# A change to a kernel

A Trainium2 kernel in raw Bass. Each change is traced through the code before it is run; then its result is given, and at the end why.

## The inputs

From the reference program:

~~~python
kernel_name = 'mk_seq_postln_d2_jaxref_r8_f2ff04'
~~~

The reference program's inputs, by name, type and shape:

~~~text
L0_attn_x: float32 [2, 1024, 128]
L0_attn_Wq: float32 [128, 128]
L0_attn_bq: float32 [128]
L0_attn_Wk: float32 [128, 128]
L0_attn_bk: float32 [128]
L0_attn_Wv: float32 [128, 1024]
L0_attn_bv: float32 [1024]
L0_attn_gamma: float32 [128]
L0_attn_beta: float32 [128]
L0_ffn_w1_w: float32 [512, 128]
L0_ffn_w1_s: float32 [512]
L0_ffn_w2_w: float32 [512, 128]
L0_ffn_w2_s: float32 [512]
L0_ffn_h1_w: float32 [512, 512]
L0_ffn_h1_s: float32 [512]
L0_ffn_h2_w: float32 [512, 512]
L0_ffn_h2_s: float32 [512]
L0_ffn_w3_w: float32 [128, 512]
L0_ffn_w3_s: float32 [128]
L1_attn_Wq: float32 [128, 128]
L1_attn_Wk: float32 [128, 128]
L1_attn_Wv: float32 [128, 128]
L1_attn_conv_q: float32 [128, 4]
L1_attn_conv_k: float32 [128, 4]
L1_attn_conv_v: float32 [128, 4]
L1_attn_Wb: float32 [128, 4]
L1_attn_fir_short: float32 [4, 32, 3]
L1_attn_fir_long: float32 [4, 32, 31]
L1_attn_Wg: float32 [128, 4]
L1_attn_bg: float32 [4]
L1_attn_Wl: float32 [128, 12]
L1_attn_bl: float32 [12]
L1_attn_log_temp: float32 [4]
L1_attn_rms_w: float32 [32]
L1_attn_Wo: float32 [128, 128]
L1_ffn_k0: bool [256, 512]
L1_ffn_k1: bool [512, 512]
L1_ffn_k2: bool [512, 128]
L1_ffn_s0: float32 []
L1_ffn_s1: float32 []
L1_ffn_s2: float32 []
~~~

## The kernel

This version passes the check below. Parts that the changes do not touch are left out, as marked.

~~~python
import concourse.bass as bass
from concourse import mybir
from contextlib import ExitStack
F32, F32R, BF16, U8 = mybir.dt.float32, mybir.dt.float32r, mybir.dt.bfloat16, mybir.dt.uint8
ALU = mybir.AluOpType
ACT = mybir.ActivationFunctionType
AX = mybir.AxisListType
P = 128
D = 128
B, S = 2, 1024
NT = B * S // P
GT = 512
GROUPS = B * S // GT
H0 = 8
NH = B * H0
DK0 = D // H0
SCORE_SCALE = float(DK0) ** -0.5
FH = 512
FB = FH // P
LN_EPS = 1e-5
C = 32
CONV, FIRS, FIRL = 4, 3, 31
# ... lines 23 to 29 left out
def split3(engine, link, parts, src, rest, done):
    link(engine.tensor_copy(parts[:, 0], src[:]))
    link(engine.tensor_tensor(rest[:, 0], src[:], parts[:, 0], ALU.subtract))
    link(engine.tensor_copy(parts[:, 1], rest[:, 0]))
    link(engine.tensor_tensor(rest[:, 1], rest[:, 0], parts[:, 1], ALU.subtract))
# ... lines 35 to 42 stand in the diff
    def sb(name, shape, dt=F32):
        return ctx.enter_context(nc.sbuf_tensor(name, shape, dt))
    early = ExitStack()
    early_sems = []
    def sem(name):
        early_sems.append(early.enter_context(nc.semaphore(name)))
        return early_sems[-1]
    ps = ctx.enter_context(nc.psum_tensor("ps", [P, 8, 512], F32))
    X = sb("X", [P, NT, D])
    ident, ident_bf = sb("ident", [P, P]), sb("ident_bf", [P, P], BF16)
    neg_half = sb("neg_half", [P, 16])
    st6, mv, rs = sb("st6", [P, GROUPS, 4, 6]), sb("mv", [P, GROUPS, 4, 2]), sb("rs", [P, GROUPS, 4])
    xn = sb("xn", [P, 2, 4, P])
    eps_l2, eps_rms = sb("eps_l2", [P, 1]), sb("eps_rms", [P, 1])
    wqkv, wgates = sb("wqkv", [P, 3, P]), sb("wgates", [P, 20])
    prep = sb("prep", [P, 4 * P * CONV])
    tap_rows = prep[:, 0:3 * P * CONV].rearrange("p (i c) -> p i c", i=3)
    wc_full = prep[:, 3 * P * CONV:].rearrange("p (k c) -> p k c", k=CONV)
    bc = prep[:].rearrange("p (b c n e) -> p b c n e", b=B, c=4, n=8)
    wc_hi, wc_lo = sb("wc_hi", [P, 3, CONV, P], F32R), sb("wc_lo", [P, 3, CONV, P], F32R)
    gate_bias, temp = sb("gate_bias", [P, 16]), sb("temp", [P, 4])
    head_ones, eye32 = sb("head_ones", [P, P]), sb("eye32", [P, C])
    low_mask, up_mask = sb("low_mask", [P, C]), sb("up_mask", [P, C])
    w4_in, wc_full_ready, wc_ready = sem("w4_in"), sem("wc_full_ready"), sem("wc_ready")
# ... lines 67 to 71 left out
    W1, W2, WH1, WH2, W3 = 0, FH, 2 * FH, 2 * FH + FB * FH, 2 * FH + 2 * FB * FH
    WCOLS = W3 + FB * D
    w_raw = sbw("w_raw", [P, WCOLS])
    w_hi, w_lo = sbw("w_hi", [P, WCOLS], F32R), sbw("w_lo", [P, WCOLS], F32R)
    ffn_scale = sbw("ffn_scale", [P, 4, FB])
    w3s = sbw("w3s", [P, 1])
    w_in, w_split = sem("ffn_w_in"), sem("ffn_w_split")
    W_LOADS = 10
    sub = ExitStack()
    def sb(name, shape, dt=F32):
        return sub.enter_context(nc.sbuf_tensor(name, shape, dt))
# ... lines 83 to 113 stand in the diff
        shift_split, shift_in = sem("shift_split"), sem("shift_in")
# ... lines 115 to 127 stand in the diff
            for h in range(NH):
                if shift_step(h) == step:
                    ring["shift", h] = len(ring)
                for t in range(8):
                    if score_step(h, t) == step:
                        ring["score", h, t, 0] = len(ring)
                        ring["score", h, t, 1] = len(ring)
        ring_order = sorted(ring, key=ring.get)
        @block.sync
        def _(sp):
# ... lines 138 to 197 stand in the diff
                    for dst, name, n in ((gate_bias[:, 0:4], "bg", 4), (gate_bias[:, 4:16], "bl", 12), (temp[:], "log_temp", 4)):
                        sp.dma_start(dst, dr["L1_attn_" + name].rearrange("(o n) -> o n", o=1).broadcast_to([P, n])).then_inc(w4_in, 16)
# ... lines 200 to 212 stand in the diff
                    act.wait_ge(v_psum, g - 1)
# ... lines 214 to 229 stand in the diff
                    h = unit[1]
                    if h >= 2:
                        act.wait_ge(shift_in, 64 * (h - 1))
                    nc.scalar.copy(shift_sb[:, h % 2, :], ps[0:16, RINGB + i % RING, 0:P]).then_inc(ring_done, 1)
                else:
                    _, h, t, half = unit
                    n = 8 * h + t
                    if n >= PROBS and half == 0:
                        act.wait_ge(pv_done, n - PROBS + 1)
                    nc.scalar.activation(prob[:, n % PROBS, GT * half:GT * half + GT], ps[:, RINGB + i % RING, :], ACT.Exp,
                                         scale=SCORE_SCALE).then_inc(ring_done, 1)
        @block.gpsimd
        def _(pool):
            link = Chain(pool, pool_step)
            link(nc.gpsimd.memset(ident[:], 0.0))
            nc.gpsimd.affine_select(out=ident[:], in_=ident[:], compare_op=ALU.not_equal, fill=1.0, base=0,
# ... lines 246 to 261 stand in the diff
                pool.wait_ge(max_done, 8 * (h + 1))
                if h >= 2:
                    pool.wait_ge(ring_psum, ring["shift", h - 2] + 1)
# ... lines 265 to 267 left out
            def finish_head(h):
                pool.wait_ge(folded_ready, 2 * h + 2)
                f = folded[:, h % 2]
                link(nc.gpsimd.tensor_tensor(att[:], f[:, :, 0:DK0], rsum[:].rearrange("p (m o) -> p m o", o=1).broadcast_to([P, 8, DK0]), ALU.mult))
                tile = X[:, h, :]
                nc.gpsimd.tensor_tensor(tile, tile, att[:].rearrange("p m e -> p (m e)"), ALU.add).then_inc(out_added, 1)
            def split_weights(i):
                cols = slice(512 * i, 512 * i + 512)
                nc.gpsimd.tensor_copy(w_hi[:, cols], w_raw[:, cols]).then_inc(w_split, 1)
                pool.wait_ge(w_split, 2 * i + 1)
                nc.gpsimd.tensor_tensor(w_lo[:, cols], w_raw[:, cols], w_hi[:, cols].bitcast(F32), ALU.subtract).then_inc(w_split, 1)
            def convolve_weights(i):
                pool.wait_ge(w4_in, 16 * W4_LOADS)
                if i:
                    pool.wait_ge(wc_ready, 2 * i)
                taps = tap_rows[:, i, :].rearrange("p (c k) -> p k c", k=CONV)
                for k in range(CONV):
                    last = nc.gpsimd.tensor_tensor(wc_full[:, k, :], wqkv[:, i, :], taps[:, k, :], ALU.mult)
                last.then_inc(wc_full_ready, 1)
                pool.wait_ge(wc_full_ready, i + 1)
                nc.gpsimd.tensor_copy(wc_hi[:, i], wc_full).then_inc(wc_ready, 1)
                pool.wait_ge(wc_ready, 2 * i + 1)
                nc.gpsimd.tensor_tensor(wc_lo[:, i], wc_full, wc_hi[:, i].bitcast(F32), ALU.subtract).then_inc(wc_ready, 1)
            def make_masks():
# ... lines 292 to 294 left out
                for h in range(4):
                    q = slice(32 * h, 32 * h + 32)
                    link(nc.gpsimd.memset(head_ones[q, q], 1.0))
                    link(nc.gpsimd.tensor_copy(eye32[q, :], ident[q, q]))
# ... lines 299 to 301 left out
                                                 pattern=[[1, C]], channel_multiplier=-1))
            WSPLITS = WCOLS // 512
            for h in range(NH):
# ... lines 305 to 318 stand in the diff
        @block.vector
        def _(dve):
            link = Chain(dve, dve_step)
            def stats(g):
                dve.wait_ge(x_in[g], 16)
                for n in range(4):
                    last = nc.vector.bn_stats(st6[:, g, n, :], X[:, 4 * g + n, :])
# ... lines 326 to 332 stand in the diff
                    dve.wait_ge(xnT_psum, g - 1)
                for n in range(4):
# ... lines 335 to 375 stand in the diff
                if k == 0 and h >= 2:
                    dve.wait_ge(shift_split, h - 1)
                pair = ps[:, MAXB + 2 * (s % 2):MAXB + 2 * (s % 2) + 2, :].rearrange("p c t -> p (c t)")
                nc.vector.tensor_reduce(nmx[:, h % 2, k:k + 1], pair, AX.X, ALU.max, negate=True).then_inc(max_done, 1)
            def fold(h):
# ... lines 381 to 384 left out
                nc.vector.transpose(f.rearrange("p m e -> p (m e)"), ps[:, PVB, 0:256]).then_inc(folded_ready, 1)
                dve.wait_ge(folded_ready, 2 * h + 1)
                if h >= 1:
                    dve.wait_ge(out_added, h)
                nc.vector.reciprocal(rsum[:], f[:, :, DK0]).then_inc(folded_ready, 1)
# ... lines 390 to 401 stand in the diff
                    pe.wait_ge(xnT_ready, g)
# ... lines 403 to 425 stand in the diff
                    pe.wait_ge(stack_in[p], 64 * (h // STACKS + 1))
                if s >= 2:
                    pe.wait_ge(max_done, s - 1)
                bank = MAXB + 2 * (s % 2)
                nc.tensor.matmul(ps[:, bank, :], qst[0:48, p, P * k:P * k + P], kst[0:48, p, 0:GT], start=True, stop=True)
                nc.tensor.matmul(ps[:, bank + 1, :], qst[64:112, p, P * k:P * k + P], kst[64:112, p, GT:S],
                                 start=True, stop=True).then_inc(max_psum, 1)
            def shift_to_rows(h):
# ... lines 434 to 437 left out
                nc.tensor.transpose(ps[0:16, RINGB + i % RING, 0:P], nsplit[:, h % 2, :].bitcast(F32), ident[:]).then_inc(ring_psum, 1)
            def scores(h, t):
                p = h % STACKS
                if h == 0 and t == 0:
                    pe.wait_ge(ones_in, 2 * 16)
                if t == 0:
                    pe.wait_ge(shift_in, 64 * (h + 1))
                for half in range(2):
                    i, r = ring["score", h, t, half], 64 * half
                    if i >= RING:
                        pe.wait_ge(ring_done, i - RING + 1)
                    nc.tensor.matmul(ps[:, RINGB + i % RING, :], kst[r:r + 50, p, P * t:P * t + P], qst[r:r + 50, p, GT * half:GT * half + GT],
                                     start=True, stop=True).then_inc(ring_psum, 1)
            def pv(h, t):
# ... lines 452 to 458 stand in the diff
                for j in range(4):
                    last = nc.tensor.matmul(ps[32 * j:32 * j + 32, PVB, 0:256], vp[:, h, t, :], prob[:, n % PROBS, 256 * j:256 * j + 256],
                                            start=(t == 0), stop=(t == 7), skip_group_check=True)
                last.then_inc(pv_done, 1)
            for step in range(LAST + 1):
                for h in range(NH):
# ... lines 465 to 476 stand in the diff
                    for t in range(8):
                        if pv_step(h, t) == step:
                            pv(h, t)
# ... lines 480 to 484 left out
    hf = sb3("hf", [P, FB, GT])
    h_hi, h_lo = sb3("h_hi", [P, 2, FB, GT], F32R), sb3("h_lo", [P, 2, FB, GT], F32R)
    y_feat = sb3("y_feat", [P, GT])
    mv2, st62, rs2 = sb3("mv2", [P, GROUPS, 4, 2]), sb3("st62", [P, GROUPS, 4, 6]), sb3("rs2", [P, GROUPS, 4])
    with nc.Block() as block:
        stats_ready, rstd_ready, x1_ready = sem("ln1_stats"), sem("ln1_rstd"), sem("x1_ready")
        stats2_ready, rstd2_ready, x2_ready = sem("ln2_stats"), sem("ln2_rstd"), sem("x2_ready")
        xT_psum, xT_hi, xT_lo = sem("x1T_psum"), sem("x1T_hi"), sem("x1T_lo")
        gate_psum, up_psum = sem("gate_psum"), sem("up_psum")
        silu_done, h_ready = sem("silu_done"), sem("h_ready")
        hid_psum, gelu_done = sem("hid_psum"), sem("gelu_done")
        hi_ready, lo_ready = sem("h_hi_ready"), sem("h_lo_ready")
        y_psum, y_scaled, yT_psum, y_added = sem("y_psum"), sem("y_scaled"), sem("yT_psum"), sem("y_added")
        dve_step, pool_step = sem("dve_step3"), sem("pool_step3")
        @block.scalar
        def _(act):
            def transposed(g):
                act.wait_ge(xT_psum, g + 1)
                nc.scalar.copy(xt_hi[:], ps[:, 1, :]).then_inc(xT_hi, 1)
            def silus(g):
                for o in range(FB):
# ... lines 506 to 508 left out
                    nc.scalar.activation(hf[:, o, :], ps[:, o, :], ACT.Silu, scale=ffn_scale[:, 0, o:o + 1]).then_inc(silu_done, 1)
            transposed(0)
            silus(0)
            for g in range(GROUPS):
                for layer in (1, 2):
                    for o in range(FB):
                        act.wait_ge(hid_psum, 8 * g + 4 * (layer - 1) + o + 1)
                        act.wait_ge(lo_ready, 12 * g + 4 * (layer - 1) + o + 1)
                        nc.scalar.activation(hf[:, o, :], ps[:, 4 * (layer - 1) + o, :], ACT.Gelu,
                                             scale=ffn_scale[:, 1 + layer, o:o + 1]).then_inc(gelu_done, 1)
# ... lines 519 to 525 left out
                nc.scalar.activation(y_feat[:], ps[:, 7, :], ACT.Copy, scale=w3s[:, 0:1]).then_inc(y_scaled, 1)
        @block.gpsimd
        def _(pool):
            link = Chain(pool, pool_step)
            def rstd(g, stats, rstd_sem, mvt, rst):
                pool.wait_ge(stats, g + 1)
                link(nc.gpsimd.tensor_scalar(rst[:, g, :], mvt[:, g, :, 1], LN_EPS, None, ALU.add))
# ... lines 533 to 546 left out
        def _(dve):
# ... lines 548 to 580 left out
            for g in range(GROUPS):
# ... lines 582 to 593 left out
                nc.vector.tensor_tensor(x4, x4, ps[:, 6, :], ALU.add).then_inc(y_added, 1)
# ... lines 595 to 601 left out
        def _(pe):
# ... lines 603 to 609 left out
            def transposes(g):
                pe.wait_ge(x1_ready, g + 1)
                if g >= 1:
                    pe.wait_ge(gelu_done, 8 * g - 6)
                for n in range(4):
                    last = nc.tensor.transpose(ps[:, 1, P * n:P * n + P], X[:, 4 * g + n, :], ident[:])
                last.then_inc(xT_psum, 1)
            xT = xt_hi[:], xt_lo[:]
            def gate(g):
                pe.wait_ge(xT_hi, g + 1)
                pe.wait_ge(xT_lo, g + 1)
                for o in range(FB):
                    if g >= 1:
                        pe.wait_ge(gelu_done, 8 * g - 8 + o + 1)
                    product(ps[:, o, :], weights(W1 + P * o, P), xT, True, True).then_inc(gate_psum, 1)
            def up(g, blocks):
                for o in blocks:
                    if g >= 1 and o >= 2:
                        pe.wait_ge(y_added, g)
                    product(ps[:, 4 + o, :], weights(W2 + P * o, P), xT, True, True).then_inc(up_psum, 1)
            def hidden(g, layer, w0):
                src = (layer - 1) % 2
# ... lines 632 to 666 left out
    with nc.Block() as block:
        @block.gpsimd
        def _(pool):
# ... lines 670 to 672 left out
        def _(sp):
# ... lines 674 to 676 left out
        def _(act):
# ... lines 678 to 680 left out
        def _(dve):
# ... lines 682 to 684 left out
    def sem(name):
        return ctx.enter_context(nc.semaphore(name))
# ... lines 687 to 733 left out
    def rows(ap, g):
# ... lines 735 to 737 left out
    def heads(ap):
# ... lines 739 to 742 left out
    with nc.Block() as block:
# ... lines 744 to 765 left out
        oT_psum, oT_ready, y_psum, stats_ready, rstd_ready, x3_ready = (
# ... lines 767 to 769 left out
        def _(sp):
            sp.dma_start(fir_s[:], dr["L1_attn_fir_short"].rearrange("h c k -> (h c) k")).then_inc(rest_in, 16)
            sp.dma_start(fir_l[:], dr["L1_attn_fir_long"].rearrange("h c k -> (h c) k")).then_inc(rest_in, 16)
            sp.dma_start(wo1[:], dr["L1_attn_Wo"]).then_inc(rest_in, 16)
            for h in range(4):
                sp.dma_start(rmsw[32 * h:32 * h + 32, :], dr["L1_attn_rms_w"].rearrange("(p o) -> p o", o=1)).then_inc(rest_in, 16)
            sp.dma_start(k0[:], dr["L1_ffn_k0"].rearrange("(a p) n -> p a n", p=P)).then_inc(signs_in, 16)
            sp.dma_start(k1[:], dr["L1_ffn_k1"].rearrange("(a p) n -> p a n", p=P)).then_inc(signs_in, 16)
            sp.dma_start(k2[:], dr["L1_ffn_k2"].rearrange("(a p) n -> p a n", p=P)).then_inc(signs_in, 16)
            for i in range(3):
                sp.dma_start(s_in[:, i:i + 1], dr[f"L1_ffn_s{i}"].rearrange("(o n) -> o n", o=1).broadcast_to([P, 1])).then_inc(signs_in, 16)
# ... lines 781 to 806 left out
        def times_beta(engine, eng, g):
            for i, ready, done in ((0, vtok_ready, vb_ready), (1, ktok_ready, kb_ready)):
                eng.wait_ge(ready, g + 1)
                for n in range(4):
                    t = 4 * g + n
                    src = vtok[:, t, :].rearrange("p (h e) -> p h e", h=4) if i == 0 else ka[:, t, :, 0, :]
                    last = engine.tensor_tensor(vk[:, t, :, i, :], src,
                                                gates[:, t, 0:4].rearrange("p (h o) -> p h o", o=1).broadcast_to([P, 4, C]), ALU.mult)
                last.then_inc(done, 1)
# ... lines 816 to 823 left out
        def _(dve):
            link = Chain(dve, dve_step)
            def split_x(g):
                dve.wait_ge(xhi_ready, g + 1)
                cols = slice(CONV - 1 + GT * (g % 2), CONV - 1 + GT * (g % 2) + GT)
                nc.vector.tensor_tensor(x_lo[:, g // 2, cols], ps[:, 0, :], x_hi[:, g // 2, cols].bitcast(F32), ALU.subtract).then_inc(xlo_ready, 1)
# ... lines 830 to 839 left out
            def gate_logits(g):
# ... lines 841 to 843 left out
                bias = gate_bias[:].rearrange("p (o e) -> p o e", o=1)
# ... lines 845 to 909 left out
            def transitions(b):
                view = "p (n a e) -> p n a e"
                dve.wait_ge(mg_psum, b + 1)
                for c in range(4):
                    src = ps[:, c, :].rearrange(view, n=8, a=2)
# ... lines 915 to 917 left out
                for c in range(4):
                    src = ps[:, c, :].rearrange(view, n=8, a=2)
# ... lines 920 to 928 left out
            def local(g, i):
# ... lines 930 to 938 left out
                nc.vector.tensor_tensor(heads(tmp), heads(ps[:, 2 + i, :]), per_head(mixw[:, n4, 1 + i:12:3]), ALU.mult).then_inc(local_used, 1)
            def blend_global(i):
                g = FINAL[i]
                dve.wait_ge(o_psum, 1)
                nc.vector.tensor_tensor(heads(blend[:, g, :]), ps[:, 4:8, P * g:P * g + P].rearrange("p h (n e) -> p n h e", e=C), per_head(gates[:, 4 * g:4 * g + 4, 4:8]), ALU.mult).then_inc(dve_step, 1)
# ... lines 944 to 946 left out
                nc.vector.tensor_tensor(blend[:, g, :], blend[:, g, :], vtok[:, 4 * g:4 * g + 4, :].rearrange("p n d -> p (n d)"), ALU.add).then_inc(blended, 1)
            def sum_squares(i):
                g = FINAL[i]
                dve.wait_ge(osq_ready, i + 1)
                nc.vector.tensor_reduce(oss[:, g, :], osq[:, i % 2, :].rearrange("p (a e) -> p a e", e=C), AX.X, ALU.add).then_inc(oss_ready, 1)
            def scale_o(i):
# ... lines 953 to 955 left out
                nc.vector.tensor_tensor(b3, b3, ors[:, g, :].rearrange("p (a o) -> p a o", o=1).broadcast_to([P, 16, C]), ALU.mult).then_inc(o_scaled, 1)
            def residual(i):
# ... lines 958 to 966 left out
                last.then_inc(stats_ready, 1)
# ... lines 968 to 976 left out
            dve.wait_ge(short_done, B)
# ... lines 978 to 997 left out
        def _(pool):
# ... lines 999 to 1016 left out
            for b in range(B):
                pool.wait_ge(silu_done, 6 * b + 6)
                for t in range(FIRS):
                    pool.wait_ge(ss_psum, 2 * GROUPS)
                    src = vpad[:, b, FIRL - FIRS + t:FIRL - FIRS + t + S]
# ... lines 1022 to 1041 left out
            for i, g in enumerate(FINAL):
# ... lines 1043 to 1046 left out
                nc.gpsimd.tensor_tensor(v4, v4, tapped[:, GT:2 * GT], ALU.add).then_inc(local_ready, 1)
            def rstd(i):
                g = FINAL[i]
                pool.wait_ge(stats_ready, i + 1)
# ... lines 1051 to 1055 left out
        def _(act):
            nc.scalar.activation(temp[:], temp[:], ACT.Exp, scale=-1.0).then_inc(temp_exp, 1)
            act.wait_ge(padded, 1)
            def load_x(g):
# ... lines 1060 to 1062 left out
                nc.scalar.copy(xf[:], ps[:, 0, :]).then_inc(xf_ready, 1)
                cols = slice(CONV - 1 + GT * (g % 2), CONV - 1 + GT * (g % 2) + GT)
                nc.scalar.copy(x_hi[:, g // 2, cols], ps[:, 0, :]).then_inc(xhi_ready, 1)
            def norms(g, i):
# ... lines 1067 to 1069 left out
                nc.scalar.activation(rn[:, i, :], ps[:, (3, 2)[i], :], ACT.Ln, bias=eps_l2[:, 0:1]).then_inc(ln_done, 1)
                act.wait_ge(ln_done, 2 * g + i + 1)
                nc.scalar.activation(rn[:, i, :], rn[:, i, :], ACT.Exp, scale=-0.5).then_inc(rn_ready, 1)
            def vtok_copy(g):
                act.wait_ge(vtok_psum, g + 1)
                nc.scalar.copy(vtok[:, 4 * g:4 * g + 4, :].rearrange("p n d -> p (n d)"), ps[:, 0, :]).then_inc(vtok_ready, 1)
            def ktok_copy(g):
                act.wait_ge(ktok_psum, g + 1)
                nc.scalar.copy(ka[:, 4 * g:4 * g + 4, :, 0, :], heads(ps[:, 0, :])).then_inc(ktok_ready, 1)
            load_x(0)
            for g in range(GROUPS):
                for i in range(3):
                    act.wait_ge(conv_psum, 3 * g + i + 1)
                    dst = (rows(ks, g), rows(qs, g), v_rows(g))[i]
                    nc.scalar.activation(dst, ps[:, (1, 2, 1)[i], :], ACT.Silu).then_inc(silu_done, 1)
# ... lines 1085 to 1098 left out
            for g in range(GROUPS):
                act.wait_ge(fir_psum, g + 1)
                nc.scalar.copy(long_[:, g // 2, GT * (g % 2):GT * (g % 2) + GT], ps[:, g, :]).then_inc(fir_begun, 1)
# ... lines 1102 to 1137 left out
        def _(pe):
            def transposes(g):
                if g >= 3:
                    pe.wait_ge(ktok_ready, g - 2)
                for n in range(4):
                    last = nc.tensor.transpose(ps[:, 0, P * n:P * n + P], X[:, 4 * g + n, :], ident[:])
                last.then_inc(xT_psum, 1)
            def conv(g, i):
# ... lines 1146 to 1152 left out
                for t in range(CONV):
                    cols = slice(GT * (g % 2) + t, GT * (g % 2) + t + GT)
# ... lines 1155 to 1361 left out
    with nc.Block() as block:
# ... lines 1363 to 1367 left out
        stats_ready, rstd_ready, out_ready, stored = sem("ln4_stats"), sem("ln4_rstd"), sem("out_ready"), sem("stored")
        dve_step, pool_step = sem("dve_step5"), sem("pool_step5")
        @block.sync
        def _(sp):
# ... lines 1372 to 1377 left out
        def _(act):
# ... lines 1379 to 1401 left out
        def _(pool):
# ... lines 1403 to 1418 left out
        def _(dve):
# ... lines 1420 to 1458 left out
        def _(pe):
            def transposes(g):
                if g >= 1:
                    pe.wait_ge(relu_done, 8 * g - 6)
                for n in range(4):
                    last = nc.tensor.transpose(ps[:, 1, P * n:P * n + P], X[:, 4 * g + n, :], ident[:])
                last.then_inc(xT_psum, 1)
# ... lines 1466 to 1506 left out
def kernel(**inputs):
# ... lines 1508 to 1524 left out
    dr = {n: nc.dram_tensor(n, a.shape, _mybir.dt.from_np(a.dtype), kind="ExternalInput").ap() for n, a in arrays.items()}
# ... lines 1526 to 1529 left out
~~~

## The check

Each version is built for the chip and then run in the instruction-level simulator with its race detector on. The run must end, and the outputs must be finite and agree with the reference within bounds. A version can fail by a data race, a semaphore race, a deadlock, NaN or inf, wrong values, a read of memory that it has not written, or a refusal by the build. The simulator fills memory that was never written with NaN and refuses most reads of bytes that still belong to an earlier tile. The race detector takes semaphore waits and drains, with what follows from them, as order. Queue order serves between TensorE's matmuls and transposes, except in the row-tile case below; on another engine it does not order a compute instruction's write after an earlier compute instruction's read, whatever the distance. It also counts as data races, when nothing orders them, two engines on one PSUM bank and 32-partition quadrant, reads included; two matmuls from different row tiles of one tiling mode into one bank and quadrant; and two Pool instructions in which different Q7 cores both read or both write the same 16 partitions, the cores being counted from each operand's start partition. A wait on an engine's compute instruction covers its earlier compute instructions. Most reads of SBUF or PSUM bytes last written under another tensor's name are refused, padding included.

## Change 1, to the kernel above

~~~diff
--- before.py
+++ after.py
@@ -35,8 +35,8 @@
     engine.tensor_copy(parts[:, 2], rest[:, 1]).then_inc(done, 1)
 def build(nc, dr, out_dram):
     x_dram = dr["L0_attn_x"]
-    q_scratch = nc.dram_tensor("q_scratch", (3, B, P, S), F32, kind="Internal").ap()
-    k_scratch = nc.dram_tensor("k_scratch", (3, B, P, S), F32, kind="Internal").ap()
+    q_scratch = nc.dram_tensor("q_scratch", (B, P, 3, S), F32, kind="Internal").ap()
+    k_scratch = nc.dram_tensor("k_scratch", (B, P, 3, S), F32, kind="Internal").ap()
     with ExitStack() as ctx:
         program(nc, dr, out_dram, x_dram, q_scratch, k_scratch, ctx)
 def program(nc, dr, out_dram, x_dram, q_scratch, k_scratch, ctx):
@@ -83,31 +83,33 @@
     STACKS = 4
     PROBS = 6
     RING = 3
-    LAG = 5
+    LAG = 8
     PV_LAG = 2
     MAXB, RINGB, PVB = 0, 4, 7
     wq, wk = sb("wq", [P, P]), sb("wk", [P, P])
     bq, bk, gam, bet = sb("bq", [P, 1]), sb("bk", [P, 1]), sb("gam", [P, 1]), sb("bet", [P, 1])
-    wv_sum, bv_sum = sb("wv_sum", [P, P]), sb("bv_sum", [P, P])
+    wv_sum, bv_sum = sb("wv_sum", [P, P]), sb("bv_sum", [1, P])
     xnT = sb("xnT", [P, 2, GT])
     qsp, ksp = sb("qsp", [P, 2, 2, GT], F32R), sb("ksp", [P, 2, 2, GT], F32R)
     vp = sb("vp", [P, NH, 8, 32])
     qst, kst = sb("qst", [P, STACKS, S], F32R), sb("kst", [P, STACKS, S], F32R)
     prob = sb("prob", [P, PROBS, S])
-    wv, bv_rows, ones_row = prob[:, 0, :], prob[:, 1, :], prob[0:2, 2, :]
+    wv, bv_row, ones_row = prob[:, 0, :], prob[0:1, 1, :], prob[0:2, 2, :]
     nmx = sb("nmx", [P, 2, 8])
     nsplit = sb("nsplit", [P, 2, 16], F32R)
     shift_sb = sb("shift_sb", [16, 2, P], F32R)
     folded = sb("folded", [P, 2, 8, 32])
+    one = sb("one", [1, P])
     rsum, att = sb("rsum", [P, 8]), sb("att", [P, 8, DK0])
     with nc.Block() as block:
         x_in = [sem(f"x_in{g}") for g in range(GROUPS)]
-        weights_in, v_weights_in = sem("weights_in"), sem("v_weights_in")
+        ln_weights_in, qk_weights_in, v_weights_in = sem("ln_weights_in"), sem("qk_weights_in"), sem("v_weights_in")
         ident_ready, ones_set, ones_in = sem("ident_ready"), sem("ones_set"), sem("ones_in")
         stats_ready, rstd_ready, xn_ready = sem("stats_ready"), sem("rstd_ready"), sem("xn_ready")
         xnT_psum, xnT_ready, wv_summed = sem("xnT_psum"), sem("xnT_ready"), sem("wv_summed")
         q_psum, k_psum, v_psum = sem("q_psum"), sem("k_psum"), sem("v_psum")
         q_hi, k_hi, q_lo, k_lo, v_ready = sem("q_hi"), sem("k_hi"), sem("q_lo"), sem("k_lo"), sem("v_ready")
+        first_rows_stored = sem("first_rows_stored")
         splits_stored = [sem(f"splits_stored{g}") for g in range(GROUPS)]
         stack_in = [sem(f"stack_in{p}") for p in range(STACKS)]
         max_psum, max_done = sem("max_psum"), sem("max_done")
@@ -115,13 +117,15 @@
         ring_psum, ring_done = sem("ring_psum"), sem("ring_done")
         pv_done, folded_ready, out_divided, out_added = sem("pv_done"), sem("folded_ready"), sem("out_divided"), sem("out_added")
         dve_step, pool_step = sem("dve_step1"), sem("pool_step1")
-        T_BANK, Q_BANK, K_BANK, V_BANK = 4, 5, 6, 7
+        T_BANK, V_BANK = 4, 7
+        Q_BANK, K_BANK = (0, 2, 5, 5), (1, 3, 6, 6)
+        EARLY = 2 * DK0
         def score_step(h, t):
             return 8 * (h + 1) + LAG + t
         def pv_step(h, t):
             return score_step(h, max(t, 1)) + PV_LAG
         def shift_step(h):
-            return 8 * (h + 1) + 1
+            return 8 * (h + 1) + 2
         LAST = pv_step(NH - 1, 7) + 1
         ring = {}
         for step in range(LAST + 1):
@@ -138,60 +142,67 @@
             xg = x_dram.rearrange("(n p) d -> p n d", p=P)
             for g in range(GROUPS):
                 sp.dma_start(X[:, 4 * g:4 * g + 4, :], xg[:, 4 * g:4 * g + 4, :]).then_inc(x_in[g], 16)
-            def store_splits(g):
+            def store_rows(g, rows, done):
                 b, cols = g // 2, slice(GT * (g % 2), GT * (g % 2) + GT)
-                q_rows = q_scratch[:, b, :, cols].rearrange("a p t -> p a t")
-                k_rows = k_scratch[:, b, :, cols].rearrange("a p t -> p a t")
+                q_rows, k_rows = q_scratch[b, rows, :, cols], k_scratch[b, rows, :, cols]
                 sp.wait_ge(q_lo, g + 1)
-                sp.dma_start(q_rows[:, 0:2], qsp[:, g % 2].bitcast(F32)).then_inc(splits_stored[g], 16)
-                sp.dma_start(q_rows[:, 2:3], qsp[:, g % 2, 0:1].bitcast(F32)).then_inc(splits_stored[g], 16)
+                sp.dma_start(q_rows[:, 0:2], qsp[rows, g % 2].bitcast(F32)).then_inc(done, 16)
+                sp.dma_start(q_rows[:, 2:3], qsp[rows, g % 2, 0:1].bitcast(F32)).then_inc(done, 16)
                 sp.wait_ge(k_lo, g + 1)
-                sp.dma_start(k_rows[:, 1:3], ksp[:, g % 2].bitcast(F32)).then_inc(splits_stored[g], 16)
-                sp.dma_start(k_rows[:, 0:1], ksp[:, g % 2, 0:1].bitcast(F32)).then_inc(splits_stored[g], 16)
+                sp.dma_start(k_rows[:, 1:3], ksp[rows, g % 2].bitcast(F32)).then_inc(done, 16)
+                sp.dma_start(k_rows[:, 0:1], ksp[rows, g % 2, 0:1].bitcast(F32)).then_inc(done, 16)
             def load_stacks(h):
                 b, p = h // 8, h % STACKS
                 rows = slice(DK0 * (h % 8), DK0 * (h % 8) + DK0)
-                if h % 8 == 0:
+                if h == 0:
+                    sp.wait_ge(first_rows_stored, 2 * 4 * 16)
+                if h == 2 or h == 8:
                     sp.wait_ge(splits_stored[2 * b], 4 * 16)
                     sp.wait_ge(splits_stored[2 * b + 1], 4 * 16)
                 if h >= STACKS:
                     sp.wait_ge(ring_psum, ring["score", h - STACKS, 7, 1] + 1)
                 for r in (0, 64):
-                    sp.dma_start(qst[r:r + 48, p, :].bitcast(F32), q_scratch[:, b, rows, :]).then_inc(stack_in[p], 16)
-                    sp.dma_start(kst[r:r + 48, p, :].bitcast(F32), k_scratch[:, b, rows, :]).then_inc(stack_in[p], 16)
+                    sp.dma_start(qst[r:r + 48, p, :].bitcast(F32), q_scratch[b, rows].rearrange("e a t -> (e a) t")).then_inc(stack_in[p], 16)
+                    sp.dma_start(kst[r:r + 48, p, :].bitcast(F32), k_scratch[b, rows].rearrange("e a t -> (e a) t")).then_inc(stack_in[p], 16)
             def load_shift(h):
                 sp.wait_ge(ring_done, ring["shift", h] + 1)
                 for r in (48, 112):
-                    for j in range(2):
-                        sp.dma_start(qst[r + j:r + j + 1, h % STACKS, :].bitcast(F32),
-                                     shift_sb[8 * j:8 * j + 8, h % 2, :].bitcast(F32)).then_inc(shift_in, 16)
+                    sp.dma_start(qst[r:r + 2, h % STACKS, :].bitcast(F32), shift_sb[:, h % 2, :].bitcast(F32)).then_inc(shift_in, 16)
+            sp.dma_start(wv, dr["L0_attn_Wv"]).then_inc(v_weights_in, 16)
+            sp.dma_start(bv_row, dr["L0_attn_bv"].rearrange("(o n) -> o n", o=1)).then_inc(v_weights_in, 16)
             sp.wait_ge(ones_set, 1)
             for r in (48, 112):
                 sp.dma_start(kst[r:r + 2, :, :].bitcast(F32), ones_row.rearrange("p (o t) -> p o t", o=1).broadcast_to([2, STACKS, S])).then_inc(ones_in, 16)
-            store_splits(0)
-            store_splits(1)
+            early_rows, other_rows, all_rows = slice(0, EARLY), slice(EARLY, P), slice(0, P)
+            store_rows(0, early_rows, first_rows_stored)
+            store_rows(1, early_rows, first_rows_stored)
             load_stacks(0)
-            store_splits(2)
+            store_rows(0, other_rows, splits_stored[0])
+            store_rows(1, other_rows, splits_stored[1])
             load_stacks(1)
-            store_splits(3)
             load_stacks(2)
-            for o, name in ((W1, "w1"), (W2, "w2")):
-                sp.dma_start(w_raw[:, o:o + FH], dr[f"L0_ffn_{name}_w"]).then_inc(w_in, 16)
-            for o, name, n in ((WH1, "h1", FH), (WH2, "h2", FH), (W3, "w3", D)):
-                sp.dma_start(w_raw[:, o:o + FB * n].rearrange("p (k n) -> p k n", k=FB),
-                             dr[f"L0_ffn_{name}_w"].rearrange("(k p) n -> p k n", p=P)).then_inc(w_in, 16)
-            for i, name in enumerate(("w1", "w2", "h1", "h2")):
-                sp.dma_start(ffn_scale[:, i, :], dr[f"L0_ffn_{name}_s"]).then_inc(w_in, 16)
-            sp.dma_start(w3s[:], dr["L0_ffn_w3_s"].rearrange("(p o) -> p o", o=1)).then_inc(w_in, 16)
+            store_rows(2, all_rows, splits_stored[2])
+            store_rows(3, all_rows, splits_stored[3])
+            def load_ffn_weights():
+                for o, name in ((W1, "w1"), (W2, "w2")):
+                    sp.dma_start(w_raw[:, o:o + FH], dr[f"L0_ffn_{name}_w"]).then_inc(w_in, 16)
+                for o, name, n in ((WH1, "h1", FH), (WH2, "h2", FH), (W3, "w3", D)):
+                    sp.dma_start(w_raw[:, o:o + FB * n].rearrange("p (k n) -> p k n", k=FB),
+                                 dr[f"L0_ffn_{name}_w"].rearrange("(k p) n -> p k n", p=P)).then_inc(w_in, 16)
+                for i, name in enumerate(("w1", "w2", "h1", "h2")):
+                    sp.dma_start(ffn_scale[:, i, :], dr[f"L0_ffn_{name}_s"]).then_inc(w_in, 16)
+                sp.dma_start(w3s[:], dr["L0_ffn_w3_s"].rearrange("(p o) -> p o", o=1)).then_inc(w_in, 16)
             for h in range(NH):
                 load_shift(h)
                 if h + 3 < NH:
                     load_stacks(h + 3)
-                if h == 0:
+                if h == 1:
+                    load_ffn_weights()
+                if h == 3:
                     for i, n in enumerate(CONVS):
                         sp.dma_start(wqkv[:, i, :], dr[f"L1_attn_W{n}"]).then_inc(w4_in, 16)
                         sp.dma_start(tap_rows[:, i, :], dr[f"L1_attn_conv_{n}"].rearrange("(o c) k -> o (c k)", o=1).broadcast_to([P, P * CONV])).then_inc(w4_in, 16)
-                if h == 1:
+                if h == 4:
                     sp.dma_start(wgates[:, 0:4], dr["L1_attn_Wb"]).then_inc(w4_in, 16)
                     sp.dma_start(wgates[:, 4:8], dr["L1_attn_Wg"]).then_inc(w4_in, 16)
                     sp.dma_start(wgates[:, 8:20], dr["L1_attn_Wl"]).then_inc(w4_in, 16)
@@ -200,13 +211,11 @@
         @block.scalar
         def _(act):
             for dst, src in ((gam, "gamma"), (bet, "beta"), (bq, "bq"), (bk, "bk")):
-                act.dma_start(dst[:], dr["L0_attn_" + src].rearrange("(p o) -> p o", o=1)).then_inc(weights_in, 16)
+                act.dma_start(dst[:], dr["L0_attn_" + src].rearrange("(p o) -> p o", o=1)).then_inc(ln_weights_in, 16)
             for dst, src in ((wq, "Wq"), (wk, "Wk")):
-                act.dma_start(dst[:], dr["L0_attn_" + src]).then_inc(weights_in, 16)
-            act.dma_start(wv, dr["L0_attn_Wv"]).then_inc(v_weights_in, 16)
-            act.dma_start(bv_rows, dr["L0_attn_bv"].rearrange("(o n) -> o n", o=1).broadcast_to([P, H0 * D])).then_inc(v_weights_in, 16)
+                act.dma_start(dst[:], dr["L0_attn_" + src]).then_inc(qk_weights_in, 16)
             nc.scalar.preload_act_table_set("exp_and_others")
-            act.wait_ge(weights_in, 6 * 16)
+            act.wait_ge(ln_weights_in, 4 * 16)
             def load_xnT(g):
                 act.wait_ge(xnT_psum, g + 1)
                 if g >= 2:
@@ -214,16 +223,36 @@
                 nc.scalar.activation(xnT[:, g % 2, :].rearrange("p (j m r) -> p j m r", j=2, m=8),
                                      ps[:, T_BANK, :].rearrange("p (j r m) -> p j m r", j=2, m=8),
                                      ACT.Identity, scale=gam[:, 0:1], bias=bet[:, 0:1]).then_inc(xnT_ready, 1)
-            load_xnT(0)
-            for g in range(GROUPS):
+            def leading_q(g):
                 if g >= 2:
                     act.wait_ge(splits_stored[g - 2], 4 * 16)
+                    act.wait_ge(first_rows_stored, 2 * 4 * 16)
                 act.wait_ge(q_psum, g + 1)
-                nc.scalar.activation(qsp[:, g % 2, 0, :], ps[:, Q_BANK, :], ACT.Identity, bias=bq[:, 0:1]).then_inc(q_hi, 1)
+                nc.scalar.activation(qsp[:, g % 2, 0, :], ps[:, Q_BANK[g], :], ACT.Identity, bias=bq[:, 0:1]).then_inc(q_hi, 1)
+            def leading_k(g):
                 act.wait_ge(k_psum, g + 1)
-                nc.scalar.activation(ksp[:, g % 2, 0, :], ps[:, K_BANK, :], ACT.Identity, bias=bk[:, 0:1]).then_inc(k_hi, 1)
-                if g + 1 < GROUPS:
-                    load_xnT(g + 1)
+                nc.scalar.activation(ksp[:, g % 2, 0, :], ps[:, K_BANK[g], :], ACT.Identity, bias=bk[:, 0:1]).then_inc(k_hi, 1)
+            def values(g):
+                b, half = g // 2, g % 2
+                act.wait_ge(v_psum, g + 1)
+                nc.scalar.copy(vp[:, 8 * b:8 * b + 8, 4 * half:4 * half + 4, 0:DK0],
+                               ps[:, V_BANK, :].rearrange("p (t h e) -> p h t e", t=4, e=DK0)).then_inc(v_ready, 1)
+            load_xnT(0)
+            leading_q(0)
+            load_xnT(1)
+            leading_k(0)
+            leading_q(1)
+            leading_k(1)
+            values(0)
+            load_xnT(2)
+            values(1)
+            load_xnT(3)
+            leading_q(2)
+            leading_k(2)
+            values(2)
+            leading_q(3)
+            leading_k(3)
+            values(3)
             for i, unit in enumerate(ring_order):
                 act.wait_ge(ring_psum, i + 1)
                 if unit[0] == "shift":
@@ -246,16 +275,22 @@
                                     pattern=[[-1, P]], channel_multiplier=1).then_inc(ident_ready, 1)
             nc.gpsimd.memset(ones_row, 1.0).then_inc(ones_set, 1)
             link(nc.gpsimd.memset(neg_half[:], -0.5))
+            nc.gpsimd.memset(one[:], 1.0).then_inc(ones_set, 1)
             def rstd(g):
                 pool.wait_ge(stats_ready, g + 1)
-                link(nc.gpsimd.tensor_scalar(rs[:, g, :], mv[:, g, :, 1], LN_EPS, None, ALU.add))
                 nc.gpsimd.tensor_tensor(rs[:, g, :], rs[:, g, :], neg_half[:, 0:4], ALU.pow).then_inc(rstd_ready, 1)
             rstd(0)
             rstd(1)
+            pool.wait_ge(v_weights_in, 2 * 16)
+            for src, dst in ((wv, wv_sum), (bv_row, bv_sum)):
+                n8 = src.rearrange("p (n e) -> p n e", e=H0)
+                link(nc.gpsimd.tensor_tensor(n8[:, :, 0:4], n8[:, :, 0:4], n8[:, :, 4:8], ALU.add))
+                link(nc.gpsimd.tensor_tensor(n8[:, :, 0:2], n8[:, :, 0:2], n8[:, :, 2:4], ALU.add))
+                nc.gpsimd.tensor_tensor(dst[:].rearrange("p (n o) -> p n o", o=1), n8[:, :, 0:1], n8[:, :, 1:2], ALU.add).then_inc(wv_summed, 1)
             rstd(2)
             rstd(3)
             link(nc.gpsimd.memset(vp[:, :, :, 17:32], 0.0))
-            nc.gpsimd.memset(vp[:, :, :, 16:17], 1.0).then_inc(ones_set, 1)
+            nc.gpsimd.memset(vp[:, :, :, DK0:DK0 + 1], 1.0).then_inc(ones_set, 1)
             link(nc.gpsimd.memset(eps_l2[:], 1e-6))
             link(nc.gpsimd.memset(eps_rms[:], LN_EPS))
             def split_shift(h):
@@ -305,14 +340,14 @@
                 split_shift(h)
                 if h >= 2:
                     finish_head(h - 2)
-                if 1 <= h < 7:
-                    if h == 1:
+                if 4 <= h < 10:
+                    if h == 4:
                         pool.wait_ge(w_in, 16 * W_LOADS)
-                    for i in range(2 * h - 2, min(2 * h, WSPLITS)):
+                    for i in range(2 * h - 8, min(2 * h - 6, WSPLITS)):
                         split_weights(i)
-                if 7 <= h < 10:
-                    convolve_weights(h - 7)
-                if h == 10:
+                if 10 <= h < 13:
+                    convolve_weights(h - 10)
+                if h == 13:
                     make_masks()
             finish_head(NH - 2)
             finish_head(NH - 1)
@@ -326,7 +361,8 @@
                 link(last)
                 for n in range(4):
                     last = nc.vector.bn_aggr(mv[:, g, n, :], st6[:, g, n, :])
-                last.then_inc(stats_ready, 1)
+                link(last)
+                nc.vector.tensor_scalar(rs[:, g, :], mv[:, g, :, 1], LN_EPS, None, ALU.add).then_inc(stats_ready, 1)
             def normalise(g):
                 dve.wait_ge(rstd_ready, g + 1)
                 if g >= 2:
@@ -335,41 +371,29 @@
                     last = nc.vector.tensor_scalar(xn[:, g % 2, n, :], X[:, 4 * g + n, :], mv[:, g, n, 0:1],
                                                    rs[:, g, n:n + 1], ALU.subtract, ALU.mult)
                 last.then_inc(xn_ready, 1)
-            def left_over(g):
+            def rest_q(g):
                 dve.wait_ge(q_hi, g + 1)
-                nc.vector.scalar_tensor_tensor(qsp[:, g % 2, 1, :], ps[:, Q_BANK, :], bq[:, 0:1], qsp[:, g % 2, 0, :].bitcast(F32),
+                nc.vector.scalar_tensor_tensor(qsp[:, g % 2, 1, :], ps[:, Q_BANK[g], :], bq[:, 0:1], qsp[:, g % 2, 0, :].bitcast(F32),
                                                ALU.add, ALU.subtract).then_inc(q_lo, 1)
+            def rest_k(g):
                 dve.wait_ge(k_hi, g + 1)
-                nc.vector.scalar_tensor_tensor(ksp[:, g % 2, 1, :], ps[:, K_BANK, :], bk[:, 0:1], ksp[:, g % 2, 0, :].bitcast(F32),
+                nc.vector.scalar_tensor_tensor(ksp[:, g % 2, 1, :], ps[:, K_BANK[g], :], bk[:, 0:1], ksp[:, g % 2, 0, :].bitcast(F32),
                                                ALU.add, ALU.subtract).then_inc(k_lo, 1)
-            def values(g):
-                b, half = g // 2, g % 2
-                dve.wait_ge(v_psum, g + 1)
-                heads = vp[:, 8 * b:8 * b + 8, 4 * half:4 * half + 4, 0:16].rearrange("p h t e -> p t h e")
-                for t in range(4):
-                    last = nc.vector.tensor_tensor(heads[:, t], ps[:, V_BANK, 128 * t:128 * t + 128].rearrange("p (h e) -> p h e", e=16),
-                                                   bv_sum[:].rearrange("p (h e) -> p h e", e=16), ALU.add)
-                last.then_inc(v_ready, 1)
+            dve.wait_ge(ln_weights_in, 4 * 16)
             stats(0)
             stats(1)
             normalise(0)
-            dve.wait_ge(v_weights_in, 2 * 16)
-            nc.vector.tensor_reduce(wv_sum[:], wv.rearrange("p (n e) -> p n e", e=H0), AX.X, ALU.add).then_inc(wv_summed, 1)
             normalise(1)
-            nc.vector.tensor_reduce(bv_sum[:], bv_rows.rearrange("p (n e) -> p n e", e=H0), AX.X, ALU.add).then_inc(wv_summed, 1)
             stats(2)
-            left_over(0)
+            rest_q(0)
+            rest_k(0)
             stats(3)
+            rest_q(1)
+            rest_k(1)
             normalise(2)
-            dve.wait_ge(wv_summed, 2)
-            values(0)
-            left_over(1)
             normalise(3)
-            values(1)
-            left_over(2)
-            values(2)
-            left_over(3)
-            values(3)
+            rest_q(2)
+            rest_k(2)
             def row_max(h, k):
                 s = 8 * h + k
                 dve.wait_ge(max_psum, s + 1)
@@ -390,12 +414,18 @@
             for step in range(LAST + 2):
                 if step < 8 * NH:
                     row_max(step // 8, step % 8)
+                if step == 3:
+                    rest_q(3)
+                    rest_k(3)
                 for h in range(NH):
                     if pv_step(h, 7) == step:
                         fold(h)
         @block.tensor
         def _(pe):
             pe.wait_ge(ident_ready, 1)
+            def warm(columns, count):
+                for _ in range(count):
+                    nc.tensor.matmul(ps[:, V_BANK, 0:P], columns, ident[:], start=True, stop=True)
             def transposes(g):
                 pe.wait_ge(xn_ready, g + 1)
                 if g >= 1:
@@ -403,23 +433,42 @@
                 for n in range(4):
                     last = nc.tensor.transpose(ps[:, T_BANK, P * n:P * n + P], xn[:, g % 2, n, :], ident[:])
                 last.then_inc(xnT_psum, 1)
+            def project_q(g):
+                if g == 0:
+                    pe.wait_ge(qk_weights_in, 2 * 16)
+                pe.wait_ge(xnT_ready, g + 1)
+                if g == 3:
+                    pe.wait_ge(q_lo, g)
+                nc.tensor.matmul(ps[:, Q_BANK[g], :], wq[:], xnT[:, g % 2, :], start=True, stop=True).then_inc(q_psum, 1)
+            def project_k(g):
+                if g == 3:
+                    pe.wait_ge(k_lo, g)
+                nc.tensor.matmul(ps[:, K_BANK[g], :], wk[:], xnT[:, g % 2, :], start=True, stop=True).then_inc(k_psum, 1)
+            def project_v(g):
+                if g == 0:
+                    pe.wait_ge(wv_summed, 2)
+                    pe.wait_ge(ones_set, 2)
+                else:
+                    pe.wait_ge(v_ready, g)
+                for n in range(4):
+                    out = ps[:, V_BANK, P * n:P * n + P]
+                    nc.tensor.matmul(out, xnT[:, g % 2, P * n:P * n + P], wv_sum[:], start=True, stop=False)
+                    last = nc.tensor.matmul(out, one[:], bv_sum[:], start=False, stop=True)
+                last.then_inc(v_psum, 1)
+            warm(ident[:], 12)
             transposes(0)
-            for g in range(GROUPS):
-                pe.wait_ge(xnT_ready, g + 1)
-                if g >= 1:
-                    pe.wait_ge(q_lo, g)
-                nc.tensor.matmul(ps[:, Q_BANK, :], wq[:], xnT[:, g % 2, :], start=True, stop=True).then_inc(q_psum, 1)
-                if g >= 1:
-                    pe.wait_ge(k_lo, g)
-                nc.tensor.matmul(ps[:, K_BANK, :], wk[:], xnT[:, g % 2, :], start=True, stop=True).then_inc(k_psum, 1)
-                if g + 1 < GROUPS:
-                    transposes(g + 1)
-                pe.wait_ge(wv_summed, 2)
-                if g >= 1:
-                    pe.wait_ge(v_ready, g)
-                for n in range(4):
-                    last = nc.tensor.matmul(ps[:, V_BANK, P * n:P * n + P], xnT[:, g % 2, P * n:P * n + P], wv_sum[:], start=True, stop=True)
-                last.then_inc(v_psum, 1)
+            project_q(0)
+            transposes(1)
+            project_k(0)
+            project_q(1)
+            project_k(1)
+            project_v(0)
+            transposes(2)
+            project_v(1)
+            project_q(2)
+            project_k(2)
+            transposes(3)
+            project_v(2)
             def row_scores(h, k):
                 s, p = 8 * h + k, h % STACKS
                 if k == 0:
@@ -452,7 +501,7 @@
                 n = 8 * h + t
                 pe.wait_ge(ring_done, ring["score", h, t, 1] + 1)
                 if n == 0:
-                    pe.wait_ge(ones_set, 2)
+                    pe.wait_ge(ones_set, 3)
                     pe.wait_ge(v_ready, GROUPS)
                 if t == 0 and h >= 1:
                     pe.wait_ge(folded_ready, 2 * h - 1)
@@ -465,12 +514,25 @@
                     for t in range(8):
                         if score_step(h, t) == step:
                             scores(h, t)
+                if step == 0:
+                    pe.wait_ge(q_lo, 2)
+                    pe.wait_ge(k_lo, 2)
                 if step == shift_step(0):
                     pe.wait_ge(q_lo, GROUPS)
                     pe.wait_ge(k_lo, GROUPS)
-                    pe.wait_ge(xnT_ready, GROUPS)
                 if step < 8 * NH:
                     row_scores(step // 8, step % 8)
+                if step == 1:
+                    project_q(3)
+                if step == 2:
+                    project_k(3)
+                if step == 3:
+                    project_v(3)
+                if step == 5:
+                    pe.wait_ge(v_ready, GROUPS)
+                if 5 <= step < shift_step(0) + LAG:
+                    for _ in range(2):
+                        nc.tensor.matmul(ps[:, PVB, 256:256 + P], wq[:], ident[:], start=True, stop=True)
                 for h in range(NH):
                     if shift_step(h) == step:
                         shift_to_rows(h)
~~~

### Trace

1. The hunks in order:
 - Scratch: `q_scratch`, `k_scratch` go from (3,B,P,S) to (B,P,3,S).
 - Constants and tensors: `LAG` 5 to 8; `bv_sum` becomes [1,P], `bv_row` is `prob[0:1,1,:]`, new `one` [1,P]; `weights_in` splits in two; new `first_rows_stored`.
 - Banks and steps: per-group `Q_BANK=(0,2,5,5)`, `K_BANK=(1,3,6,6)`; `EARLY=32`; `shift_step` is now 8(h+1)+2.
 - SP: `store_rows` by row range, stack loads as `e a t -> (e a) t`, `load_shift` with one DMA per r, `wv`/`bv_row` loads moved here, later FFN loads.
 - ACT: reordered q, k, v work; `values` moves here from DVE.
 - Pool: weight sums as add trees, `one` memset, only the pow left in `rstd`, later head numbers for weight work.
 - DVE: eps add into `rs`, `rest_q`, `rest_k`, group 3 at step 3.
 - PE: warm matmuls, split projections, bias by a K=1 matmul, group 3 at steps 1 to 3, filler matmuls in bank 7, `ones_set` 3.

2. Scratch layout. `q_scratch[b, rows, :, cols]` has shape [n,3,512] and takes [n,2,512] then [n,1,512]. Loading `q_scratch[b, rows]` as (e a) gives 48 rows in the same order for q and k, so the contraction pairs the same (e,a). Rows per head are 16, and heads 0 and 1 use rows 0 to 31, which equals `EARLY`. `first_rows_stored` gets 2 calls × 4 DMAs × 16 = 128, the value waited for. `splits_stored[g]` gets 64. Head 2 waits for both groups of b=0 and head 8 for both of b=1. This closes.

3. `load_shift`, by count. Before, two r times two j gave 4 DMAs, 64 per head. Now
`sp.dma_start(qst[r:r + 2, h % STACKS, :].bitcast(F32), shift_sb[:, h % 2, :].bitcast(F32)).then_inc(shift_in, 16)`
runs for r = 48 and 112 only: 2 × 16 = 32 per head. The destination has 2×1024 elements and the source 16×128, both 2048, in the same order, so the values are right. Do the waits follow the new count? PE's `scores` has `if t == 0: pe.wait_ge(shift_in, 64 * (h + 1))`, and ACT has `act.wait_ge(shift_in, 64 * (h - 1))`. Both are printed, and neither is inside a changed line. No other printed increment of `shift_in` exists, and its only SP producer is `load_shift`.

4. Can 64 be reached when head 0 needs it? `score_step(0,0)` = 8 + 8 + 0 = 16. `shift_step(0)` = 10 and `shift_step(1)` = 18. The ring order is shift 0 at index 0, then scores of head 0 from step 16, so ("score",0,0,0) is 1; shift 1 comes at step 18, after the scores of steps 16 and 17. SP runs `load_shift(0)` after `ring_done` ≥ 1, bringing `shift_in` to 32. It goes on to `load_shift(1)`, which waits for `ring_done` ≥ `ring["shift", 1] + 1`. ACT can give that only after `ring_psum` passes the scores of steps 16 and 17 and the shift transpose of step 18. PE stands in step 16 at `shift_in` ≥ 64 and has issued only shift 0. PE waits for SP, SP for ACT, ACT for PE: a cycle with no timing freedom. With 32 per head, 64 needs head 1's shift rows, which lie behind the blocked score.

5. Does anything stop the run before step 16? Startup on PE: `warm` writes bank 7 after `ident_ready`. `project_q(0)` needs `qk_weights_in` 32 and `xnT_ready` 1. `project_v(0)` needs `wv_summed` 2 and `ones_set` 2. Pool posts `ones_set` from `ones_row`, `one`, then the `vp` column, in that order, so value 2 covers `one`. The first two come before `rstd(0)`, and the sums follow `rstd(1)` and the SP loads, which wait for nothing. No cycle here.

6. Weight sums. `n8` is [P,128,8] for `wv` and [1,128,8] for `bv_row`; 8 to 4 to 2 to 1, with `link` between dependent adds. The bytes are in `prob` slots 0 and 1, overwritten by ACT only after `ring_psum` from scores, which PE issues after `wv_summed` ≥ 2. Slot 2 (`ones_row`) is read by the DMAs counted in `ones_in`, waited for at `scores(0,0)`. The bias matmul has operands of one partition starting at 0; each column block starts, accumulates and ends before the next start, so clearing the bank's bits loses no open sum.

7. `xnT` halves and bank 4. ACT's `load_xnT(2)` waits `v_psum` ≥ 1, so `project_v(0)` has read half 0, and PE's q and k reads precede it. `load_xnT(3)` waits `v_psum` ≥ 2 likewise. PE reaches `project_v(1)` with `v_ready` 1 from `values(0)`, which ACT issues before `load_xnT(2)`. No deadlock among these.

8. Banks. Row scores at step 0 use banks 0 and 1 after `q_lo` 2 and `k_lo` 2, hence after ACT and DVE have read banks 0 to 3. Group 3 reuses bank 5 after `q_lo` 3 and bank 6 after `k_lo` 3. `project_v(3)` at step 3 waits `v_ready` 3. DVE's `rest_q(3)` at step 3 waits `q_hi` 4, which PE's step 1 feeds. Filler writes bank 7 from step 5 only after `v_ready` 4, and `pv` first comes at step 19. Bank 4 is free for shift 0, since `v_ready` 4 covers ACT's earlier `load_xnT(3)`.

9. `qsp` reuse: `leading_q(2)` waits `splits_stored[0]` 64 and `first_rows_stored` 128; SP needs only `q_lo` and `k_lo` 2 for those, after `ones_set` 1. `rs` is written by DVE after linked `bn_aggr`, powered by Pool after `stats_ready`, and read after `rstd_ready`. PE therefore arrives at step 16 with no race or unwritten read found.

10. Weighing. The one fault is the stale multiplier 64 against 32 increments per head. It is certain on every schedule and is met at the first score of head 0. The places run through before it closed. The forecast is a hang, with PE stuck at `shift_in` ≥ 64 while the semaphore holds 32.

Verdict before the run: it deadlocks (chance of passing: 2 in 100).

### Result

The version deadlocked.

~~~text
DeadlockException: Deadlock detected!
simulate(): machine quiescent with 21 timeline(s) still parked — deadlock:
  core 0 I-1022: parked on SemWait { wait: SyncWait { sync_type: semaphore, id: 139, ant_name: Some("max_done"), wait_mode: sem_ge_imm, wait_value: Some(24), wait_reg: None }, receive_overhead_ns: 8 }
  core 0 I-120: parked on SemWait { wait: SyncWait { sync_type: semaphore, id: 143, ant_name: Some("ring_done"), wait_mode: sem_ge_imm, wait_value: Some(8), wait_reg: None }, receive_overhead_ns: 0 }
  core 0 I-1378: parked on SemWait { wait: SyncWait { sync_type: semaphore, id: 138, ant_name: Some("max_psum"), wait_mode: sem_ge_imm, wait_value: Some(17), wait_reg: None }, receive_overhead_ns: 11 }
  core 0 I-1877: parked on SemWait { wait: SyncWait { sync_type: semaphore, id: 141, ant_name: Some("shift_in"), wait_mode: sem_ge_imm, wait_value: Some(64), wait_reg: None }, receive_overhead_ns: 29 }
  core 0 I-299: parked on SemWait { wait: SyncWait { sync_type: semaphore, id: 142, ant_name: Some("ring_psum"), wait_mode: sem_ge_imm, wait_value: Some(2), wait_reg: None }, receive_overhead_ns: 8 }
[cut]
~~~

## Trying a fix

Steps 3 and 4 found this: I-1877 is the `scores` wait for `shift_in` 64, against 32 per head; I-120 is SP's `ring_done` 8 for head 1, I-299 ACT's `ring_psum` 2. The message is cut. Both `shift_in` multipliers must become 32, keeping the merged DMA.

~~~diff
--- before.py
+++ after.py
@@ -259,5 +259,5 @@
                     h = unit[1]
                     if h >= 2:
-                        act.wait_ge(shift_in, 64 * (h - 1))
+                        act.wait_ge(shift_in, 32 * (h - 1))
                     nc.scalar.copy(shift_sb[:, h % 2, :], ps[0:16, RINGB + i % RING, 0:P]).then_inc(ring_done, 1)
                 else:
@@ -491,5 +491,5 @@
                     pe.wait_ge(ones_in, 2 * 16)
                 if t == 0:
-                    pe.wait_ge(shift_in, 64 * (h + 1))
+                    pe.wait_ge(shift_in, 32 * (h + 1))
                 for half in range(2):
                     i, r = ring["score", h, t, half], 64 * half
~~~

Head 0 now needs 32, which `load_shift(0)` supplies alone. Head h + 1 transposes its shift two steps after PE's wait for head h, so its increments are ordered after that wait and, for ACT's wait, after the counted ones. `shift_sb` reuse stays covered. The remaining risk is a race or wrong values past step 16 that the hang hid, the new bias matmul or scratch order among them; the recount found none. Chance of passing: 88 in 100.

The patched version passed the check.

The pass confirms the count of 32 per head and shows no later fault that the hang hid. The patch cures the fault: both waits again ask for exactly the DMAs of the heads that they cover, with no order added and the merged DMA kept. Neither hunk was tested alone, and the patched version was not run on a chip. The printed lines show no other wait on `shift_in` to mend.

## Why change 1 failed

The threshold of a wait that must cover whole rounds is the increments per round times the rounds it must cover; a threshold that needs a later round, itself behind the wait, can never be met. The rule is arithmetic in the code. Before the change, the inner `for j in range(2)` made it four DMAs per head, which gave the 64 that both waits name. The Trainium skill's page on debugging hangs counts unsatisfiable semaphore waits among the causes, so a chip would hang too.

The trace in hindsight. The forecast was right, by the real cause: steps 3 and 4 decided it. ACT's wait, which step 3 only quotes, would by the count have blocked as well: its old form asks 128 before head 3's shift copy, when heads 0 to 2 give 96. Step 9's "SP needs only `q_lo` and `k_lo` 2 for those, after `ones_set` 1" is false: `load_stacks(0)` also makes SP wait for `first_rows_stored` 128 before `splits_stored[0]` is fed. None of this alters the result. The patched version keeps the lines of steps 6 to 9, and the check found no fault in them.

To carry over. When a change merges, splits, adds or drops DMAs or other instructions that increment a semaphore, recount the increments per round and compare them with the multiplier in every wait on that semaphore, on every engine, unchanged lines included.
